# A change to a kernel

A Trainium2 kernel in raw Bass. Each change is traced through the code before it is run; then its result is given, and at the end why.

## The inputs

From the reference program:

~~~python
kernel_name = 'mk_perceiver_d1_seqx_r2_14e91f'
~~~

The reference program's inputs, by name, type and shape:

~~~text
x: float32 [1, 256, 512]
ctx_1024: float32 [1, 25088, 512]
L0_xattn_wi: float32 [512, 64]
L0_xattn_Wo: float32 [1024, 512]
L0_xattn_bo: float32 [512]
L0_attn_qK: float32 [512, 512]
L0_attn_qV: float32 [512, 512]
L0_attn_kK: float32 [512, 512]
L0_attn_kV: float32 [512, 512]
L0_attn_vK: float32 [512, 512]
L0_attn_vV: float32 [512, 512]
L0_attn_pK: float32 [512, 512]
L0_attn_pV: float32 [512, 512]
L0_attn_fK: float32 [2048, 512]
L0_attn_fV: float32 [2048, 512]
L0_ffn_w12: float32 [8, 2048, 512]
L0_ffn_w3: float32 [8, 512, 1024]
L0_ffn_gate_w: float32 [8, 512]
~~~

## The kernel

This version passes the check below. Parts that the changes do not touch are left out, as marked.

~~~python
from contextlib import ExitStack
import concourse.bass as bass
from concourse import mybir
F32 = mybir.dt.float32
F32R = mybir.dt.float32r
ALU = mybir.AluOpType
ACT = mybir.ActivationFunctionType
AX = mybir.AxisListType
P = 128
EPS = 1e-5
BIG = 3.0e38
def perceiver_layer(nc, x, ctxT, wi, Wo, bo, qKT, qV, kKT, kV, vKT, vV, pKT, pV, fKT, fV, w12T, w3T, gateT, out):
    T, C = x.shape
    S = ctxT.shape[1]
    DH = wi.shape[1]
    N = qV.shape[0]
    NF = fV.shape[0]
    E, _, H2 = w12T.shape
    H = H2 // 2
    ST = T // P
    KC = C // P
# ... lines 22 to 26 left out
    D = C // HEADS
# ... lines 28 to 33 left out
    UNIT = KC * N
    SLOTS = 12
    CAP = P
    assert HALF0 == 256 and STEPS % 2 == 0 and ST == 2 and KC == 4 and 2 * DH == P
    PSCALE = float(C) ** -0.5
    HSCALE = float(D) ** -0.5
    XSCALE = float(DH) ** -0.5
    with ExitStack() as ctx:
        def sb(name, shape, dt=F32):
            return ctx.enter_context(nc.sbuf_tensor(name, shape, dt))
        def sem(name):
            return ctx.enter_context(nc.semaphore(name))
# ... lines 46 to 57 stand in the diff
        k_split = w_split[:, 0, 0, :].rearrange("p (h n) -> p h n", h=2)
        v_rows = kv[:, 1, :].rearrange("p (g c) -> p g c", c=P)
        q_hi = hidT[:, 0, 0:2, :].rearrange("p a t -> p (a t)")
        q_lo = hidT[:, 1, 0:2, :].rearrange("p a t -> p (a t)")
        q_full = sb("q_full", [P, T])
        o_acc = sb("o_acc", [P, T])
        wi_sb = sb("wi_sb", [P, KC, DH])
        xres = sb("xres", [P, ST, C])
        hln = sb("hln", [P, ST, C])
        hT = sb("hT", [P, KC, T])
        ident = sb("ident", [P, P])
# ... lines 69 to 71 left out
        diag = sb("diag", [P, ST, P])
        gate_sb = sb("gate_sb", [P, KC, E])
        earlier = sb("earlier", [P, P])
        slot_id = sb("slot_id", [P, P])
        flag = sb("flag", [P, 1], mybir.dt.int32)
# ... lines 77 to 82 stand in the diff
            assert small_used[0] <= 512
            return small[:, a:a + n]
        stats = [tiny(6) for _ in range(ST)]
        mv = tiny(2 * ST).rearrange("p (s c) -> p s c", c=2)
        std = tiny(ST)
# ... lines 88 to 96 left out
        p_max, p_bias, p_sum, p_rsum = {}, {}, {}, {}
# ... lines 98 to 107 left out
        place = tiny(ST * E).rearrange("p (s e) -> p s e", s=ST)
        most = tiny(1)
        route = tiny(ST * E).rearrange("p (s e) -> p s e", s=ST)
# ... lines 111 to 115 left out
        first = tiny(ST)
# ... lines 117 to 119 left out
        FK_SLOTS, FV_SLOTS = (8, 9, 0, 1), (2, 3, 4, 5)
# ... lines 121 to 129 left out
        o_rows = probsT[:].rearrange("p g n -> p (g n)")[:, 1024:2048].rearrange("p (s n) -> p s n", s=ST)
        hp0 = ctx_flat[:, 0:1024].rearrange("p (b c k) -> p b c k", b=2, c=KC)
        hp1 = ctx_flat[:, 1024:3072].rearrange("p (b c k) -> p b c k", b=2, c=KC)
        hpT = ctx_flat[:, 7168:8192].rearrange("p (b k) -> p b k", b=2)
        fE = ctx_flat[:, 0:4096].rearrange("p (s n) -> p s n", s=ST)
# ... lines 135 to 147 stand in the diff
        ctx_in = [sem("ctx_in_even"), sem("ctx_in_odd")]
        unit_first_in = [sem(f"unit_first_in_{i}") for i in range(7)]
        unit_in = [sem(f"unit_in_{i}") for i in range(SLOTS)]
# ... lines 151 to 160 left out
        def ev(name):
            if name not in events:
                events[name] = sem(name)
            return events[name]
        def nth(m, st):
            return ST * "kqvp".index(m) + st + 1
        TURNS = ["xT", "hT", "oT", "fT", "eT"]
        def normed(name, st):
            return {"x": 0, "x1": 2 + st, "h": 3 + st, "f": 6, "e": 8}[name] + st + 1
        part_high, part_low, part_used = sem("part_high"), sem("part_low"), sem("part_used")
# ... lines 171 to 174 left out
        def expert_slots(b):
            return range(6, 12) if b == 0 else range(6)
# ... lines 177 to 179 left out
        def expert_arrived(eng, e, b, i):
            before = 32 if b or i in (1, 2, 3) else 16
            eng.wait_ge(unit_in[expert_slots(b)[i]], 8 * (e - b) + before)
        @block.sync
        def _(sp):
# ... lines 185 to 187 left out
            def load_step(s, b):
                if not isinstance(s, int) or s >= 2:
                    sp.wait_ge(kp_done, s - 1)
                sp.dma_start(ctx_buf[:, b], ctx_cols[:, :, bass.ds(2 * HALF0 + (s - 1) * STEP, STEP)]).then_inc(ctx_in[b], 16)
# ... lines 192 to 213 left out
            def load_expert_unit(e, b, i):
                e_at = bass.ds(e, 1)
                src = w12T[e_at, i * P:(i + 1) * P, :] if i < KC else w3T[e_at, (i - KC) * 4 * P:(i - KC + 1) * 4 * P, :]
# ... lines 217 to 223 left out
            for i in range(6):
                if i == 2:
                    sp.wait_ge(ev("f_out_ready"), ST)
                load_expert_unit(1, 1, i)
            with sp.Fori(2, E - 1, 2) as e:
                for b in range(2):
                    for i in range(6):
                        sp.wait_ge(part_low, 12 * (e - 2 + b) + 2 * i + 2)
# ... lines 232 to 237 left out
        def _(pool):
            pool.memset(ident[:], 0.0).then_inc(memset_done, 1)
# ... lines 240 to 261 left out
            for n, (unit, src) in enumerate((("kK", kKT), ("qK", qKT), ("vK", vKT), ("kV", kV), ("qV", qV), ("vV", vV), ("pK", pKT))):
                if n == 1:
                    pool.wait_ge(wo_in, 16)
                    pool.tensor_tensor(wo_sb[:, 0:4, :], wo_sb[:, 0:4, :], wo_sb[:, 4:8, :], ALU.add).then_inc(ev("wo_summed"), 1)
                    pool.wait_ge(ev("wo_summed"), 1)
                    pool.tensor_tensor(wo_sb[:, 0:2, :], wo_sb[:, 0:2, :], wo_sb[:, 2:4, :], ALU.add).then_inc(ev("wo_summed"), 1)
                    pool.wait_ge(ev("wo_summed"), 2)
                    pool.tensor_tensor(wo_sum, wo_sb[:, 0, :], wo_sb[:, 1, :], ALU.add).then_inc(ev("wo_summed"), 1)
                pool.wait_ge(kp_done, 3 * n + 3)
# ... lines 271 to 276 stand in the diff
                for k in range(KC):
                    for h in range(2):
# ... lines 279 to 294 left out
            def step(s, b, first=False, next_half=HALF):
                half = HALF0 if first else HALF
                nt = half // P
                slot = 0 if first else b
# ... lines 299 to 347 left out
                    turn_probs(g)
                    pv(g - 1)
# ... lines 350 to 357 stand in the diff
                        last = pe.transpose(banks[st][:, k * P:(k + 1) * P], src[:, st, k * P:(k + 1) * P], ident[:])
                    last.then_inc(ev("rows_turned"), 1)
            SB = [score_banks[:, i, :] for i in range(4)]
# ... lines 361 to 365 left out
            pe.wait_ge(ev("hT_done"), 2 * (TURNS.index("xT") + 1))
# ... lines 367 to 391 left out
            for st in range(ST):
                pe.matmul(SB[st], o_acc[:, st * P:(st + 1) * P], wo_dup, start=True, stop=True).then_inc(ev("xattn_ready"), 1)
            def attn_arrived(unit):
                slot = unit_slot[unit]
                pe.wait_ge(unit_in[slot] if unit == "pV" else unit_first_in[slot], 16)
            def key_scores(m, st, bk):
                pe.wait_ge(ev("hT_done"), ST * TURNS.index("oT" if m == "p" else "hT") + st + 1)
                for k in range(KC):
                    last = pe.matmul(bk, hT[:, k, st * P:(st + 1) * P], key_sb[m][:, k, :], start=(k == 0), stop=(k == KC - 1))
                last.then_inc(ev("key_scores"), 1)
            def turn_key_probs(m, st, bk):
                for n in range(NT):
                    last = pe.transpose(bk[:, n * P:(n + 1) * P], E_sb[m][:, st, n * P:(n + 1) * P], ident[:])
# ... lines 405 to 411 stand in the diff
                i = 2 * "kqv".index(m) + st
                key_scores(m, st, B[i])
# ... lines 414 to 421 left out
            def features_out(m, banks):
# ... lines 423 to 425 left out
                for c in range(KC):
                    for n in range(NT):
                        last = pe.matmul(banks[c // 2][:, (c % 2) * T:(c % 2 + 1) * T], val_sb[m][:, n, c * P:(c + 1) * P],
# ... lines 429 to 434 stand in the diff
            scores_of("q", 1)
            turns_of("k", 1)
# ... lines 437 to 451 left out
            def head_scores(r):
                rows = slice(D * r, D * (r + 1))
# ... lines 454 to 466 left out
            def head_turn(i):
# ... lines 468 to 475 left out
                pe.transpose(bk[:, 2 * P:3 * P], hp1[:, r % 2, c, P:2 * P], ident[:]).then_inc(ev("head_turned"), 1)
# ... lines 477 to 507 left out
            for st in range(ST):
                if st:
                    turns_of("p", st)
                pe.wait_ge(ev("key_probsT"), nth("p", st))
                for n in range(NT):
# ... lines 513 to 545 stand in the diff
            for st in range(ST):
                for k in range(KC):
                    last = pe.matmul(T6[:, st * E:(st + 1) * E], hT[:, k, st * P:(st + 1) * P], gate_sb[:, k, :],
# ... lines 549 to 585 left out
                        down(j - 1)
                down(HT - 1)
# ... lines 588 to 608 stand in the diff
                    pe.wait_ge(part_low, 12 * e + i + 1)
                    w = w_split[:, i % 4]
                    for n, (lhs, part) in enumerate(((x_hi, 0), (x_hi, 1), (x_lo, 0))):
                        for h in range(2):
                            last = pe.matmul(SB[2 * half + h], lhs[:, k, :], w[:, part, 512 * h:512 * (h + 1)],
                                             start=(k == 0 and n == 0), stop=(k == KC - 1 and n == 2))
                    last.then_inc(part_used, 1)
                def turn_hidden(half):
                    pe.wait_ge(ev("hid_made"), 2 * e + half + 1)
                    if not (first and half == 0):
                        pe.wait_ge(ev("hidT_low"), 2 * e + half)
# ... lines 620 to 637 stand in the diff
                        for n, (a, part) in enumerate(((0, 0), (0, 1), (1, 0))):
                            last = pe.matmul(y_b, hidT[:, a, j, :], w[:, part, jj, :], start=(j == 0 and n == 0),
                                             stop=(j == HT - 1 and n == 2))
                    last.then_inc(part_used, 1)
# ... lines 642 to 656 stand in the diff
                    sparse_expert(e, 0)
                    sparse_expert(e + 1, 1)
                sparse_expert(E - 2, 0)
                sparse_expert(E - 1, 1, last_one=True)
# ... lines 661 to 668 left out
        def _(act):
            def k_high(s, half):
                for h in range(2):
                    rows = slice(DH * h, DH * (h + 1))
                    act.activation(k_split[rows, h, 0:half], kp_bank[rows, 0:half], ACT.Copy).then_inc(k_hi_done, 1)
            def k_copy(half):
                act.activation(k_full[:, 0:half], kp_bank[:, 0:half], ACT.Copy).then_inc(k_full_done, 1)
            def turn_out(slot, dst, n):
                act.activation(dst, turn_bank[slot][:, 0:n], ACT.Copy).then_inc(turn_out_act, 1)
            def step(s, b, first=False, next_half=HALF):
                half = HALF0 if first else HALF
                nt = half // P
                slot = 0 if first else b
# ... lines 682 to 691 left out
                if not first:
                    act.wait_ge(delta_ready, s)
                    act.activation(fade, neg_delta, ACT.Exp).then_inc(fade_ready, 1)
# ... lines 695 to 703 left out
            def layer_norm_std(name, st):
                act.wait_ge(ev("ln_var"), normed(name, st))
                act.activation(std[:, st:st + 1], mv[:, st, 1:2], ACT.Sqrt, bias=eps_col).then_inc(ev("ln_std"), 1)
            def hT_out(name, banks, tiles=range(ST)):
                for st in tiles:
                    act.wait_ge(ev("rows_turned"), ST * TURNS.index(name) + st + 1)
                    act.activation(hT[:, :, st * P:(st + 1) * P], banks[st].rearrange("p (k t) -> p k t", k=KC),
                                   ACT.Copy).then_inc(ev("hT_done"), 1)
            SB = [score_banks[:, i, :] for i in range(4)]
            T6, T7 = bank[2], bank[3]
# ... lines 714 to 722 left out
            act.activation(q_hi, turn_bank[0][:, 0:T], ACT.Copy, scale=XSCALE).then_inc(ev("q_high"), 1)
            act.activation(q_full[:], turn_bank[0][:, 0:T], ACT.Copy).then_inc(ev("q_split"), 1)
# ... lines 725 to 729 left out
            step(LAST, 0, next_half=0)
            for st in range(ST):
# ... lines 732 to 737 stand in the diff
                               accum_out=p_sum[m][:, st:st + 1]).then_inc(ev("key_exp"), 1)
            def probsT_out(m, st):
                act.wait_ge(ev("key_turned"), nth(m, st))
                act.activation(ET_sb[m][:, :, st * P:(st + 1) * P], (T6, T7)[st][:].rearrange("p (n t) -> p n t", n=NT),
                               ACT.Copy).then_inc(ev("key_probsT"), 1)
# ... lines 743 to 753 left out
            act.activation(kh[:, 0:2, :].rearrange("p c t -> p (c t)"), B[0], ACT.Copy).then_inc(ev("kh_done"), 1)
# ... lines 755 to 757 left out
            act.activation(qh[:, 0:2, :].rearrange("p c t -> p (c t)"), B[2], ACT.Copy).then_inc(ev("qh_done"), 1)
            def head_turn_out(i):
# ... lines 760 to 762 left out
                act.activation(hpT[:, i % 2, 0:3 * P], (T6, T7)[i % 2][:, 0:3 * P], ACT.Copy).then_inc(ev("head_turn_out"), 1)
# ... lines 764 to 779 left out
            soft_exp("p", 1, B[1])
            probsT_out("p", 1)
# ... lines 782 to 803 stand in the diff
                for j in range(HT):
                    g = HT * e + j
                    act.wait_ge(h12_ready, g + 1)
                    if not isinstance(e, int) or g >= 4:
# ... lines 808 to 820 stand in the diff
                               ACT.Copy).then_inc(ev("xg_high"), 2)
            def sparse_expert(e, b, last_one=False):
                def silu(half):
                    act.wait_ge(part_used, 12 * e + 7 + half)
                    act.activation(sil_g[:, half, :], SB[2 * half], ACT.Silu).then_inc(silu_ready, 1)
                def hidden_high(half):
# ... lines 827 to 860 stand in the diff
                    sparse_expert(e, 0)
                    sparse_expert(e + 1, 1)
                sparse_expert(E - 2, 0)
                sparse_expert(E - 1, 1, last_one=True)
# ... lines 865 to 869 left out
        def _(dve):
            dve_steps = ev("dve_steps")
            count = [0]
            def then(ins):
                count[0] += 1
                ins.then_inc(dve_steps, 1)
                dve.wait_ge(dve_steps, count[0])
            def layer_norm(name, src, st, dst=hln):
# ... lines 878 to 882 left out
                dve.tensor_scalar(dst[:, st, :], src[:, st, :], mv[:, st, 0:1], rstd[:, st:st + 1],
                                  ALU.subtract, ALU.mult).then_inc(ev("ln_done"), 1)
            def k_low(h, s, half):
                rows, other = slice(DH * h, DH * (h + 1)), slice(DH * (1 - h), DH * (2 - h))
                dve.wait_ge(k_hi_done, 2 * s + h + 1)
                dve.tensor_tensor(k_split[other, h, 0:half], k_full[rows, 0:half], k_split[rows, h, 0:half].bitcast(F32),
                                  ALU.subtract).then_inc(k_lo_done, 1)
            def turn_out(slot, dst):
                dve.tensor_copy(dst, turn_bank[slot][:]).then_inc(turn_out_dve, 1)
            def maxima(s, b, half, first=False):
                for st in range(ST):
                    dve.wait_ge(scores_ready, 2 * s + st + 1)
                    tile_max = (neg_max[b] if first else neg_chunk)[:, st:st + 1]
                    dve.tensor_reduce(tile_max, score_banks[:, 2 * st:2 * st + 2, 0:half], AX.XY, ALU.max,
                                      negate=True).then_inc(max_ready if first else chunk_max, 1)
# ... lines 898 to 901 left out
            def fade_diagonal(s):
                dve.wait_ge(fade_ready, s)
                for st in range(ST):
                    dve.tensor_scalar(diag[:, st, :], ident[:], fade[:, st:st + 1], None, ALU.mult).then_inc(diag_ready, 1)
            def step(s, b, first=False, next_half=HALF):
                half = HALF0 if first else HALF
                nt = half // P
                slot = 0 if first else b
# ... lines 910 to 927 left out
                if next_half:
                    maxima(s + 1, 1 - b, next_half)
                    dve.wait_ge(max_ready, 2 * s + 4)
                    dve.tensor_tensor(neg_delta, neg_max[1 - b], neg_max[b], ALU.subtract).then_inc(delta_ready, 1)
                dve.wait_ge(o_ready, s + 1)
                if first:
                    dve.tensor_copy(o_acc[:], of_bank[:, 0:T]).then_inc(o_added, 1)
                else:
                    dve.wait_ge(o_added, s)
                    dve.tensor_tensor(o_acc[:], o_acc[:], of_bank[:, T:2 * T], ALU.mult).then_inc(o_faded, 1)
                    dve.wait_ge(o_faded, s)
                    dve.tensor_tensor(o_acc[:], o_acc[:], of_bank[:, 0:T], ALU.add).then_inc(o_added, 1)
                if next_half:
                    fade_diagonal(s + 1)
            SB = [score_banks[:, i, :] for i in range(4)]
            T6, T7 = bank[2], bank[3]
# ... lines 944 to 951 left out
            dve.scalar_tensor_tensor(out=q_lo, in0=turn_bank[0][:, 0:T], scalar=XSCALE, in1=q_hi.bitcast(F32),
                                     op0=ALU.mult, op1=ALU.subtract).then_inc(ev("q_split"), 1)
# ... lines 954 to 967 left out
            for st in range(ST):
                dve.wait_ge(ev("xattn_ready"), ST + st + 1)
                then(dve.scalar_tensor_tensor(out=xres[:, st, :], in0=SB[st], scalar=rdenom[:, st:st + 1], in1=xres[:, st, :],
                                              op0=ALU.mult, op1=ALU.add))
# ... lines 972 to 977 stand in the diff
                dve.tensor_scalar(p_bias[m][:, st:st + 1], p_max[m][:, st:st + 1], -PSCALE, None, ALU.mult).then_inc(ev("key_bias"), 1)
            def soft_norm(m, st):
                dve.wait_ge(ev("key_exp"), nth(m, st))
                then(dve.reciprocal(p_rsum[m][:, st:st + 1], p_sum[m][:, st:st + 1]))
                if m in "kq":
                    dve.tensor_scalar(E_sb[m][:, st, :], E_sb[m][:, st, :], p_rsum[m][:, st:st + 1], None, ALU.mult).then_inc(ev("key_normed"), 1)
# ... lines 984 to 993 left out
            for st in range(ST):
                dve.wait_ge(ev("v_out_ready"), st + 1)
                dve.tensor_scalar(vh[:, st, :], B[4 + st], p_rsum["v"][:, st:st + 1], None, ALU.mult).then_inc(ev("vh_done"), 1)
            def head_softmax(r):
# ... lines 998 to 1002 left out
                dve.tensor_tensor(hp0[:, r % 2], B[0].rearrange("p (c k) -> p c k", c=KC),
                                  causal[:, 1:2, :].broadcast_to([P, KC, P]), ALU.add).then_inc(ev("head_masked"), 1)
                for half in range(2):
                    dve.wait_ge(ev("head_scores"), 3 * r + 2 + half)
                    dve.tensor_tensor(hp1[:, r % 2, 2 * half:2 * half + 2, :], B[1 + half].rearrange("p (c k) -> p c k", c=2),
                                      causal[:].rearrange("p b k -> p (b k)").unsqueeze(1).broadcast_to([P, 2, T]),
                                      ALU.add).then_inc(ev("head_masked"), 1)
                dve.wait_ge(ev("head_masked"), 3 * r + 3)
                dve.tensor_reduce(h_max[:, r, 0, :], hp0[:, r % 2], AX.X, ALU.max).then_inc(ev("head_max"), 1)
                dve.tensor_reduce(h_max[:, r, 1, :], hp1[:, r % 2], AX.X, ALU.max).then_inc(ev("head_max"), 1)
                for half in range(2):
                    dve.wait_ge(ev("head_max"), 2 * r + 1 + half)
                    dve.tensor_scalar(h_bias[:, r, half, :], h_max[:, r, half, :], -HSCALE, None, ALU.mult).then_inc(ev("head_bias"), 1)
            def head_rows(r):
# ... lines 1017 to 1021 left out
                for st in range(ST):
                    ins = dve.tensor_tensor(dst[:, st], ob[:, st], h_rsum[:, r, st, :].unsqueeze(2).broadcast_to([P, KC, D]), ALU.mult)
# ... lines 1024 to 1037 left out
            for st in range(ST):
                dve.wait_ge(ev("p_out_ready"), st + 1)
                then(dve.scalar_tensor_tensor(out=h0[:, st, :], in0=B[2 + st], scalar=p_rsum["p"][:, st:st + 1],
                                              in1=h0[:, st, :], op0=ALU.mult, op1=ALU.add))
                layer_norm("f", h0, st)
# ... lines 1043 to 1054 stand in the diff
                then(dve.reciprocal(p_rsum["f"][:, st:st + 1], p_sum["f"][:, st:st + 1]))
            def feed_forward_turns(st):
                for n4 in range(1, 4, 2):
                    dve.wait_ge(ev("f_turned"), 4 * st + n4 + 1)
                    dve.wait_ge(ev("f_probsT"), 4 * st + n4)
                    dve.tensor_copy(fET[:, st, 4 * n4:4 * n4 + 4, :].rearrange("p n t -> p (n t)"), fb[st][n4]).then_inc(ev("f_probsT"), 1)
            def feed_forward_out(st):
                dve.wait_ge(ev("f_out_ready"), st + 1)
# ... lines 1063 to 1071 stand in the diff
            dve.wait_ge(ev("logits_ready"), 1)
            dve.wait_ge(ids_done, E + 2)
            dve.tensor_copy(logits, T6[:, 0:ST * E].rearrange("p (s e) -> p s e", s=ST)).then_inc(ev("logits_taken"), 1)
# ... lines 1075 to 1078 left out
            src = logits
            for n in range(2):
# ... lines 1081 to 1085 left out
                if n == 0:
                    then(dve.scalar_tensor_tensor(out=rest, in0=hot[0], scalar=-BIG, in1=logits, op0=ALU.mult, op1=ALU.add))
                    src = rest
            dve.tensor_tensor(chosen, hot[0], hot[1], ALU.add).then_inc(ev("chosen_ready"), 1)
            dve.tensor_tensor(gap, top[1], top[0], ALU.subtract).then_inc(ev("gap_ready"), 1)
# ... lines 1091 to 1100 left out
            dve.tensor_scalar(flag[:], most, float(CAP), None, ALU.is_gt).then_inc(ev("flag_ready"), 1)
            dve.wait_ge(ev("flag_ready"), 1)
            crowded = dve.value_load(flag[0:1, 0:1], min_val=0, max_val=1)
            def gate_hidden(e):
                for j in range(HT):
                    g = HT * e + j
                    dve.wait_ge(silu_ready, g + 1)
                    dve.tensor_tensor(hid[:, j, :], sil[:, j % 4, :], SB[j % 4][:, T:2 * T], ALU.mult).then_inc(hid_ready, 1)
            def add_expert(e, b, col):
                dve.wait_ge(y_ready, e + 1)
                for st in range(ST):
                    if st or not isinstance(e, int) or e:
                        dve.wait_ge(ev("x_added"), 2 * e + st)
                    last = dve.scalar_tensor_tensor(out=xres[:, st, :], in0=bank[2 * b + st][:], scalar=col[:, st, :],
                                                    in1=xres[:, st, :], op0=ALU.mult, op1=ALU.add)
                    last.then_inc(ev("x_added"), 1)
# ... lines 1117 to 1130 stand in the diff
                    dve.wait_ge(part_used, 12 * e + 7 + half)
                    dve.tensor_tensor(hid_rows[:, half, :], sil_g[:, half, :], SB[2 * half + 1], ALU.mult).then_inc(ev("hid_made"), 1)
                def hidden_low(half):
                    dve.wait_ge(ev("hidT_high"), 2 * e + half + 1)
                    hi, lo = (hidT[:, part, 4 * half:4 * half + 4, :].rearrange("p j t -> p (j t)") for part in range(2))
                    dve.tensor_tensor(lo, turn_b, hi.bitcast(F32), ALU.subtract).then_inc(ev("hidT_low"), 1)
# ... lines 1137 to 1174 stand in the diff
                    sparse_expert(e, 0)
                    sparse_expert(e + 1, 1)
                sparse_expert(E - 2, 0)
                sparse_expert(E - 1, 1, last_one=True)
                dve.wait_ge(ev("scattered"), E)
                for st in range(ST):
# ... lines 1181 to 1186 stand in the diff
                with dve.Fori(2, E - 1, 2) as e:
                    for b in range(2):
                        gate_hidden(e + b)
                        add_expert(e + b, b, route[:, :, bass.ds(e + b, 1)])
def kernel(x, ctx_1024, L0_xattn_wi, L0_xattn_Wo, L0_xattn_bo, L0_attn_qK, L0_attn_qV, L0_attn_kK, L0_attn_kV,
# ... lines 1192 to 1210 left out
    T, C = laid["x"].shape
# ... lines 1212 to 1215 left out
~~~

## The check

Each version is built for the chip and then run in the instruction-level simulator with its race detector on. The run must end, and the outputs must be finite and agree with the reference within bounds. A version can fail by a data race, a semaphore race, a deadlock, NaN or inf, wrong values, a read of memory that it has not written, or a refusal by the build. The simulator fills memory that was never written with NaN and refuses most reads of bytes that still belong to an earlier tile. The race detector takes semaphore waits and drains, with what follows from them, as order. Queue order serves between TensorE's matmuls and transposes, except in the row-tile case below; on another engine it does not order a compute instruction's write after an earlier compute instruction's read, whatever the distance. It also counts as data races, when nothing orders them, two engines on one PSUM bank and 32-partition quadrant, reads included; two matmuls from different row tiles of one tiling mode into one bank and quadrant; and two Pool instructions in which different Q7 cores both read or both write the same 16 partitions, the cores being counted from each operand's start partition. A wait on an engine's compute instruction covers its earlier compute instructions. Most reads of SBUF or PSUM bytes last written under another tensor's name are refused, padding included.

## Change 1, to the kernel above

~~~diff
--- before.py
+++ after.py
@@ -46,12 +46,17 @@
         bank = [ctx.enter_context(nc.psum_tensor(f"bank{i}", [P, 512], F32))[:] for i in range(4)]
         score_banks = ctx.enter_context(nc.psum_tensor("score_banks", [P, 4, 512], F32))
         kp_bank, turn_bank, of_bank = bank[0], bank[1:3], bank[3]
+        def here():
+            return (nc.sbuf_base + 31) // 32 * 32
+        arena_at = here()
         arena = sb("arena", [P, SLOTS + 2, UNIT])
         ctx_buf = arena[:, SLOTS - 2:SLOTS + 2, :].rearrange("p (b h) (k t) -> p b (h k) t", b=2, t=STEP)
         w_split = sb("w_split", [P, 4, 2, UNIT // 2], F32R)
         xg = sb("xg", [P, 2, KC, 2 * P], F32R)
         hidT = sb("hidT", [P, 2, HT, P], F32R)
+        probs_at = here()
         probs = sb("probs", [P, ST, STEP])
+        probsT_at = here()
         probsT = sb("probsT", [P, 4, 512])
         kv = sb("kv", [P, 2, HALF])
         k_full = kv[:, 0, :]
@@ -77,6 +82,8 @@
         h0 = kv[:]
         small = sb("small", [P, 512])
         small_used = [0]
+        def over(name, at, shape):
+            return nc.alloc_sbuf_tensor_at(name, shape, F32R, offset=at)
         def tiny(n):
             a = small_used[0]
             small_used[0] += n
@@ -135,13 +142,17 @@
         fET = ctx_flat[:, 4096:8192].rearrange("p (s n t) -> p s n t", s=ST, t=P)
         hid = ctx_flat[:, 4096:6144].rearrange("p (j t) -> p j t", t=T)
         sil = ctx_flat[:, 6144:7168].rearrange("p (b t) -> p b t", t=T)
-        sel = probs[:].rearrange("p s (e j) -> p s e j", j=CAP)
-        selT = probsT[:].rearrange("p g n -> p (g n)").rearrange("p (e s t) -> p e s t", e=E, s=ST)
-        sel_w = arena[:, SLOTS, :].rearrange("p (s e j) -> p s e j", s=ST, e=E)
+        sel = over("sel", probs_at, [P, ST, E, CAP])[:]
+        selT = over("selT", probsT_at, [P, 2, ST, P])[:]
+        sel_now = over("sel_now", probsT_at + 2048, [P, ST, 2, CAP])[:]
+        row_hi = over("row_hi", arena_at + 4 * SLOTS * UNIT, [P, ST, C])[:]
+        row_lo = over("row_lo", arena_at + 4 * (SLOTS * UNIT + ST * C), [P, ST, C])[:]
         sil_g = arena[:, SLOTS + 1, 0:1024].rearrange("p (a n) -> p a n", a=2)
         hid_rows = arena[:, SLOTS + 1, 1024:2048].rearrange("p (a n) -> p a n", a=2)
-        y_rows = [kv[:, 0, :], kv[:, 1, :]]
-        selT_now = [q_full[:].rearrange("p (s t) -> p s t", s=ST), o_acc[:].rearrange("p (s t) -> p s t", s=ST)]
+        y_hi = over("y_hi", probsT_at + 4096, [P, C])[:]
+        y_lo = over("y_lo", probsT_at + 6144, [P, C])[:]
+        route_split = sb("route_split", [P, ST, E, 2], F32R)
+        place_weight = tiny(2)
         f_part = tiny(ST * 4).rearrange("p (s n) -> p s n", s=ST)
         f_max = tiny(ST * 4).rearrange("p (s n) -> p s n", s=ST)
         x_in, wi_in, wo_in, bo_in, gate_in = (sem(n) for n in ("x_in", "wi_in", "wo_in", "bo_in", "gate_in"))
@@ -271,6 +282,10 @@
                 slot = unit_slot[unit]
                 pool.dma_start(arena[:, slot, :].rearrange("p (k n) -> p k n", n=src.shape[-1]),
                                src.rearrange("(k p) n -> p k n", p=P)).then_inc(unit_first_in[slot], 16)
+            for st in range(ST):
+                pool.wait_ge(ev("rows_high"), st + 1)
+                pool.tensor_tensor(row_lo[:, st, :], hln[:, st, :], row_hi[:, st, :].bitcast(F32),
+                                   ALU.subtract).then_inc(ev("rows_low"), 1)
         @block.tensor
         def _(pe):
             def kp(s, b, half):
@@ -350,8 +365,8 @@
                 if next_half:
                     scores(s + 1, 0, next_half)
                 pv(nt - 1)
-            def turn_rows(src, banks, name=None):
-                for st in range(ST):
+            def turn_rows(src, banks, name=None, tiles=range(ST)):
+                for st in tiles:
                     if name:
                         pe.wait_ge(ev("ln_done"), normed(name, st))
                     for k in range(KC):
@@ -405,7 +420,7 @@
                 last.then_inc(ev("key_turned"), 1)
             T6, T7 = bank[2], bank[3]
             B = SB + [bank[0], bank[1]]
-            turn_rows(hln, [T6, T7], "h")
+            turn_rows(hln, [T6, T7], "h", [0])
             def scores_of(m, st):
                 if st == 0:
                     attn_arrived(m + "K")
@@ -429,6 +444,7 @@
                                          ET_sb[m][:, n, :], start=(n == 0), stop=(n == NT - 1))
                 last.then_inc(ev(f"{m}_out_ready"), 1)
             scores_of("k", 0)
+            turn_rows(hln, [T6, T7], "h", [1])
             scores_of("k", 1)
             scores_of("q", 0)
             turns_of("k", 0)
@@ -513,33 +529,44 @@
                     last = pe.matmul(B[2 + st], ET_sb["p"][:, n, st * P:(st + 1) * P], val_sb["p"][:, n, :],
                                      start=(n == 0), stop=(n == NT - 1))
                 last.then_inc(ev("p_out_ready"), 1)
-            turn_rows(hln, [T6, T7], "f")
-            for slot in FK_SLOTS:
-                pe.wait_ge(unit_in[slot], 16)
+            turn_rows(hln, [T6, T7], "f", [0])
             FB = [SB, bank]
-            for st in range(ST):
-                pe.wait_ge(ev("hT_done"), ST * TURNS.index("fT") + st + 1)
-                for n4 in range(4):
-                    for k in range(KC):
-                        last = pe.matmul(FB[st][n4], hT[:, k, st * P:(st + 1) * P],
-                                         arena[:, FK_SLOTS[k], 512 * n4:512 * (n4 + 1)], start=(k == 0), stop=(k == KC - 1))
-                    last.then_inc(ev("f_scores"), 1)
-            for st in range(ST):
+            def f_scores(st, n4):
+                if n4 == 0:
+                    pe.wait_ge(ev("hT_done"), ST * TURNS.index("fT") + st + 1)
+                for k in range(KC):
+                    last = pe.matmul(FB[st][n4], hT[:, k, st * P:(st + 1) * P],
+                                     arena[:, FK_SLOTS[k], 512 * n4:512 * (n4 + 1)], start=(k == 0), stop=(k == KC - 1))
+                last.then_inc(ev("f_scores"), 1)
+            def f_turn(st):
                 for n in range(NFT):
                     if n % 4 == 0:
                         pe.wait_ge(ev("f_exp"), 4 * st + n // 4 + 1)
                     last = pe.transpose(FB[st][n // 4][:, (n % 4) * P:(n % 4 + 1) * P], fE[:, st, n * P:(n + 1) * P], ident[:])
                     if n % 4 == 3:
                         last.then_inc(ev("f_turned"), 1)
-                if st == 0:
-                    for slot in FV_SLOTS:
-                        pe.wait_ge(unit_in[slot], 16)
+            def f_out(st):
                 for n in range(NFT):
                     if n % 4 == 0:
                         pe.wait_ge(ev("f_probsT"), 4 * st + n // 4 + 1)
                     last = pe.matmul(FB[0][st], fET[:, st, n, :], arena[:, FV_SLOTS[n // 4], (n % 4) * C:(n % 4 + 1) * C],
                                      start=(n == 0), stop=(n == NFT - 1))
                 last.then_inc(ev("f_out_ready"), 1)
+            for slot in FK_SLOTS:
+                pe.wait_ge(unit_in[slot], 16)
+            for n4 in range(4):
+                f_scores(0, n4)
+            turn_rows(hln, [T6, T7], "f", [1])
+            f_scores(1, 0)
+            f_scores(1, 1)
+            f_turn(0)
+            f_scores(1, 2)
+            f_scores(1, 3)
+            for slot in FV_SLOTS:
+                pe.wait_ge(unit_in[slot], 16)
+            f_out(0)
+            f_turn(1)
+            f_out(1)
             turn_rows(hln, [T6, T7], "e")
             pe.wait_ge(ev("hT_done"), 2 * (TURNS.index("eT") + 1))
             pe.wait_ge(gate_in, 16)
@@ -588,21 +615,34 @@
             turn_b, y_b, acc_b = bank[0], bank[1], bank[2:4]
             def gather(e):
                 for k in range(KC):
+                    for part, rows in enumerate((row_hi, row_lo)):
+                        for st in range(ST):
+                            last = pe.matmul(SB[2 * part + k // 2][:, (k % 2) * 2 * CAP:(k % 2 + 1) * 2 * CAP],
+                                             rows[:, st, k * P:(k + 1) * P],
+                                             sel[:, st, bass.ds(e, 2), :].rearrange("p e j -> p (e j)"),
+                                             start=(st == 0), stop=(st == ST - 1))
+                last.then_inc(ev("gathered"), 2)
+            def turn_sel(e):
+                pe.wait_ge(ev("sel_staged"), e + 2)
+                for j in range(2):
                     for st in range(ST):
-                        last = pe.matmul(SB[k // 2][:, (k % 2) * 2 * CAP:(k % 2 + 1) * 2 * CAP], hln[:, st, k * P:(k + 1) * P],
-                                         sel[:, st, bass.ds(e, 2), :].rearrange("p e j -> p (e j)"),
+                        pe.transpose(SB[0][:, (ST * j + st) * P:(ST * j + st + 1) * P], sel_now[:, st, j, :].bitcast(F32), ident[:])
+                        last = pe.matmul(SB[1][:, 2 * j:2 * j + 2], sel_now[:, st, j, :],
+                                         route_split[:, st, bass.ds(e + j, 1), :].rearrange("p e a -> p (e a)"),
                                          start=(st == 0), stop=(st == ST - 1))
-                last.then_inc(ev("gathered"), 2)
+                last.then_inc(ev("sel_turned"), 2)
             def scatter(e, b, start=False, stop=False):
-                pe.wait_ge(ev("y_out"), e + 1)
-                pe.wait_ge(ev("selT_staged"), e + 1)
+                pe.wait_ge(ev("y_low"), e + 1)
                 for st in range(ST):
-                    last = pe.matmul(acc_b[st], selT_now[b][:, st, :], y_rows[b], start=start, stop=stop)
+                    pe.matmul(acc_b[st], selT[:, b, st, :], y_hi, start=start, stop=False)
+                    last = pe.matmul(acc_b[st], selT[:, b, st, :], y_lo, start=False, stop=stop)
                 last.then_inc(ev("scattered"), 1)
             def sparse_expert(e, b, first=False, last_one=False):
+                pe.wait_ge(ev("xg_high"), e - b + 2)
                 pe.wait_ge(ev("xg_low"), e - b + 2)
-                if not first:
-                    pe.wait_ge(ev("hid_made"), 2 * e)
+                if b:
+                    pe.wait_ge(ev("selT_out"), e + 1)
+                    pe.wait_ge(ev("weights_ready"), e + 1)
                 x_hi, x_lo = (xg[:, part, :, b * CAP:(b + 1) * CAP] for part in range(2))
                 for i in range(2 * KC):
                     k, half = i // 2, i % 2
@@ -620,18 +660,23 @@
                     for c in range(4):
                         last = pe.transpose(turn_b[:, c * P:(c + 1) * P], hid_rows[:, half, c * P:(c + 1) * P], ident[:])
                     last.then_inc(ev("hid_turned"), 1)
-                turn_hidden(0)
                 if not first:
                     scatter(e - 1, 1 - b, start=isinstance(e, int) and e == 1)
+                turn_hidden(0)
+                pe.wait_ge(ev("hid_made"), 2 * e + 2)
+                if b == 0:
+                    if first:
+                        pe.wait_ge(ev("route_parts"), 1)
+                    turn_sel(e)
+                elif not last_one:
+                    if isinstance(e, int) and e == 1:
+                        pe.wait_ge(ev("sel_ready"), 2)
+                    gather(e + 1)
                 turn_hidden(1)
-                if b == 1 and not last_one:
-                    gather(e + 1)
                 for i in range(2 * KC, 12):
                     pe.wait_ge(part_low, 12 * e + i + 1)
                     if i % 2 == 0:
                         pe.wait_ge(ev("hidT_low"), 2 * e + (i - 8) // 2 + 1)
-                    if i == 8 and not first:
-                        pe.wait_ge(ev("y_out"), e)
                     w = w_split[:, i % 4].rearrange("p a (j n) -> p a j n", n=C)
                     for jj in range(2):
                         j = 2 * (i - 8) + jj
@@ -642,15 +687,9 @@
             pe.wait_ge(ev("flag_ready"), 1)
             crowded = pe.value_load(flag[0:1, 0:1], min_val=0, max_val=1)
             with pe.If(crowded < 1):
+                pe.wait_ge(ev("rows_low"), ST)
                 pe.wait_ge(ev("sel_ready"), 1)
                 gather(0)
-                pe.wait_ge(ev("sel_ready"), 3)
-                for g in range(4):
-                    for c in range(4):
-                        e, st = (4 * g + c) // ST, c % ST
-                        last = pe.transpose(bank[g][:, c * P:(c + 1) * P], sel_w[:, st, e, :], ident[:])
-                    last.then_inc(ev("sel_turned"), 1)
-                pe.wait_ge(ev("selT_out"), 4)
                 sparse_expert(0, 0, first=True)
                 sparse_expert(1, 1)
                 with pe.Fori(2, E - 3, 2) as e:
@@ -732,6 +771,13 @@
                 layer_norm_std("x1", st)
                 layer_norm_std("h", st)
                 hT_out("hT", (T6, T7), [st])
+            def high(e, b, i):
+                if i % 2 == 0:
+                    expert_arrived(act, e, b, i // 2)
+                if not isinstance(e, int) or e or i >= 4:
+                    act.wait_ge(part_used, 12 * e + i - 3)
+                raw = arena[:, expert_slots(b)[i // 2], (i % 2) * 1024:(i % 2 + 1) * 1024]
+                act.activation(w_split[:, i % 4, 0, :], raw, ACT.Copy).then_inc(part_high, 1)
             def soft_exp(m, st, src):
                 act.wait_ge(ev("key_bias"), nth(m, st))
                 act.activation(E_sb[m][:, st, :], src, ACT.Exp, bias=p_bias[m][:, st:st + 1], scale=PSCALE,
@@ -782,22 +828,26 @@
             for st in range(ST):
                 layer_norm_std("f", st)
             hT_out("fT", (T6, T7))
+            fb = (SB, [b[:] for b in bank])
             for st in range(ST):
                 act.wait_ge(ev("f_bias"), st + 1)
-                fb = (SB, [b[:] for b in bank])[st]
                 for n4 in range(4):
-                    act.activation(fE[:, st, n4 * 512:(n4 + 1) * 512], fb[n4], ACT.Exp, bias=p_bias["f"][:, st:st + 1],
+                    act.activation(fE[:, st, n4 * 512:(n4 + 1) * 512], fb[st][n4], ACT.Exp, bias=p_bias["f"][:, st:st + 1],
                                    scale=PSCALE, accum_out=f_part[:, st, n4:n4 + 1]).then_inc(ev("f_exp"), 1)
-            for st in range(ST):
-                fb = (SB, [b[:] for b in bank])[st]
                 for n4 in range(0, 4, 2):
                     act.wait_ge(ev("f_turned"), 4 * st + n4 + 1)
                     if n4 or st:
                         act.wait_ge(ev("f_probsT"), 4 * st + n4)
-                    act.activation(fET[:, st, 4 * n4:4 * n4 + 4, :].rearrange("p n t -> p (n t)"), fb[n4], ACT.Copy).then_inc(ev("f_probsT"), 1)
+                    act.activation(fET[:, st, 4 * n4:4 * n4 + 4, :].rearrange("p n t -> p (n t)"), fb[st][n4], ACT.Copy).then_inc(ev("f_probsT"), 1)
+            for i in range(4):
+                high(0, 0, i)
             for st in range(ST):
                 layer_norm_std("e", st)
             hT_out("eT", (T6, T7))
+            for st in range(ST):
+                act.wait_ge(ev("ln_done"), normed("e", st))
+                act.wait_ge(ev("f_out_ready"), ST)
+                act.activation(row_hi[:, st, :], hln[:, st, :], ACT.Copy).then_inc(ev("rows_high"), 1)
             act.wait_ge(ev("gap_ready"), 1)
             act.activation(second, gap, ACT.Exp).then_inc(ev("second_ready"), 1)
             def dense_expert(e):
@@ -808,13 +858,6 @@
                         act.wait_ge(hid_ready, g - 3)
                     act.activation(sil[:, j % 4, :], SB[j % 4][:, 0:T], ACT.Silu).then_inc(silu_ready, 1)
             turn_b, y_b = bank[0], bank[1]
-            def high(e, b, i):
-                if i % 2 == 0:
-                    expert_arrived(act, e, b, i // 2)
-                if not isinstance(e, int) or e or i >= 4:
-                    act.wait_ge(part_used, 12 * e + i - 3)
-                raw = arena[:, expert_slots(b)[i // 2], (i % 2) * 1024:(i % 2 + 1) * 1024]
-                act.activation(w_split[:, i % 4, 0, :], raw, ACT.Copy).then_inc(part_high, 1)
             def gathered_high(e):
                 act.wait_ge(ev("gathered"), e + 2)
                 act.activation(xg[:, 0].rearrange("p k t -> p (k t)"), score_banks[:, 0:2, :].rearrange("p a n -> p (a n)"),
@@ -827,34 +870,34 @@
                     act.wait_ge(ev("hid_turned"), 2 * e + half + 1)
                     act.activation(hidT[:, 0, 4 * half:4 * half + 4, :].rearrange("p j t -> p (j t)"), turn_b,
                                    ACT.Copy).then_inc(ev("hidT_high"), 1)
+                if b == 0:
+                    act.wait_ge(ev("sel_ready"), 1 if isinstance(e, int) and e == 0 else 2)
+                    if not isinstance(e, int) or e:
+                        act.wait_ge(ev("sel_turned"), e)
+                    act.activation(sel_now, sel[:, :, bass.ds(e, 2), :].bitcast(F32), ACT.Copy).then_inc(ev("sel_staged"), 2)
                 for i in range(4, 10):
                     high(e, b, i)
                 silu(0)
-                high(e, b, 10)
                 silu(1)
                 hidden_high(0)
+                high(e, b, 10)
+                hidden_high(1)
                 high(e, b, 11)
-                hidden_high(1)
-                if b == 1 and not last_one:
+                if b == 0:
+                    act.wait_ge(ev("sel_turned"), e + 2)
+                    act.activation(selT.rearrange("p e s t -> p (e s t)"), SB[0], ACT.Copy).then_inc(ev("selT_out"), 2)
+                elif not last_one:
                     gathered_high(e + 1)
                 if not last_one:
                     for i in range(4):
                         high(e + 1, 1 - b, i)
                 act.wait_ge(part_used, 12 * e + 12)
-                act.activation(y_rows[b], y_b, ACT.Copy).then_inc(ev("y_out"), 1)
-                act.activation(selT_now[b].rearrange("p s t -> p (s t)"),
-                               selT[:, bass.ds(e, 1), :, :].rearrange("p e s t -> p (e s t)"),
-                               ACT.Copy).then_inc(ev("selT_staged"), 1)
+                act.wait_ge(ev("weights_ready"), e - b + 2)
+                act.activation(y_hi, y_b, ACT.Copy, scale=place_weight[:, b:b + 1]).then_inc(ev("y_high"), 1)
             act.wait_ge(ev("flag_ready"), 1)
             crowded = act.value_load(flag[0:1, 0:1], min_val=0, max_val=1)
             with act.If(crowded < 1):
-                for i in range(4):
-                    high(0, 0, i)
                 gathered_high(0)
-                for g in range(0, 4, 2):
-                    act.wait_ge(ev("sel_turned"), g + 1)
-                    act.activation(selT[:, 2 * g:2 * g + 2].rearrange("p e s t -> p (e s t)"), bank[g],
-                                   ACT.Copy).then_inc(ev("selT_out"), 1)
                 sparse_expert(0, 0)
                 sparse_expert(1, 1)
                 with act.Fori(2, E - 3, 2) as e:
@@ -972,6 +1015,10 @@
                 layer_norm("x1", xres, st, h0)
                 dve.wait_ge(ev("ln_done"), normed("x1", st))
                 layer_norm("h", h0, st)
+            def low_part(e, b, i):
+                dve.wait_ge(part_high, 12 * e + i + 1)
+                raw = arena[:, expert_slots(b)[i // 2], (i % 2) * 1024:(i % 2 + 1) * 1024]
+                return dve.tensor_tensor(w_split[:, i % 4, 1, :], raw, w_split[:, i % 4, 0, :].bitcast(F32), ALU.subtract)
             def soft_max(m, st, src):
                 dve.wait_ge(ev("key_scores"), nth(m, st))
                 then(dve.tensor_reduce(p_max[m][:, st:st + 1], src, AX.X, ALU.max))
@@ -1043,12 +1090,12 @@
             for st in range(ST):
                 then(dve.tensor_tensor(xres[:, st, :], xres[:, st, :], h0[:, st, :], ALU.add))
             fb = (SB, [b[:] for b in bank])
-            for st in range(ST):
-                for n4 in range(4):
-                    dve.wait_ge(ev("f_scores"), 4 * st + n4 + 1)
-                    then(dve.tensor_reduce(f_max[:, st, n4:n4 + 1], fb[st][n4], AX.X, ALU.max))
-                then(dve.tensor_reduce(p_max["f"][:, st:st + 1], f_max[:, st, :], AX.X, ALU.max))
-                dve.tensor_scalar(p_bias["f"][:, st:st + 1], p_max["f"][:, st:st + 1], -PSCALE, None, ALU.mult).then_inc(ev("f_bias"), 1)
+            def f_maximum(st, n4):
+                dve.wait_ge(ev("f_scores"), 4 * st + n4 + 1)
+                then(dve.tensor_reduce(f_max[:, st, n4:n4 + 1], fb[st][n4], AX.X, ALU.max))
+                if n4 == 3:
+                    then(dve.tensor_reduce(p_max["f"][:, st:st + 1], f_max[:, st, :], AX.X, ALU.max))
+                    dve.tensor_scalar(p_bias["f"][:, st:st + 1], p_max["f"][:, st:st + 1], -PSCALE, None, ALU.mult).then_inc(ev("f_bias"), 1)
             def feed_forward_sum(st):
                 dve.wait_ge(ev("f_exp"), 4 * st + 4)
                 then(dve.tensor_reduce(p_sum["f"][:, st:st + 1], f_part[:, st, :], AX.X, ALU.add))
@@ -1063,9 +1110,17 @@
                 then(dve.scalar_tensor_tensor(out=xres[:, st, :], in0=fb[0][st], scalar=p_rsum["f"][:, st:st + 1],
                                               in1=xres[:, st, :], op0=ALU.mult, op1=ALU.add))
                 layer_norm("e", xres, st)
+            for n4 in range(4):
+                f_maximum(0, n4)
+            f_maximum(1, 0)
+            f_maximum(1, 1)
             feed_forward_turns(0)
-            feed_forward_sum(0)
-            feed_forward_sum(1)
+            f_maximum(1, 2)
+            f_maximum(1, 3)
+            for st in range(ST):
+                feed_forward_sum(st)
+            for i in range(4):
+                then(low_part(0, 0, i))
             feed_forward_turns(1)
             feed_forward_out(0)
             feed_forward_out(1)
@@ -1117,14 +1172,11 @@
                 dve.memset(most, 0.0).then_inc(part_low, 12)
             turn_b = bank[0]
             def low(e, b, i):
-                dve.wait_ge(part_high, 12 * e + i + 1)
-                raw = arena[:, expert_slots(b)[i // 2], (i % 2) * 1024:(i % 2 + 1) * 1024]
-                dve.tensor_tensor(w_split[:, i % 4, 1, :], raw, w_split[:, i % 4, 0, :].bitcast(F32),
-                                  ALU.subtract).then_inc(part_low, 1)
+                low_part(e, b, i).then_inc(part_low, 1)
             def gathered_low(e):
-                dve.wait_ge(ev("xg_high"), e + 2)
-                dve.tensor_tensor(xg[:, 1].rearrange("p k t -> p (k t)"), score_banks[:, 0:2, :].rearrange("p a n -> p (a n)"),
-                                  xg[:, 0].rearrange("p k t -> p (k t)").bitcast(F32), ALU.subtract).then_inc(ev("xg_low"), 2)
+                dve.wait_ge(ev("gathered"), e + 2)
+                dve.tensor_copy(xg[:, 1].rearrange("p k t -> p (k t)"),
+                                score_banks[:, 2:4, :].rearrange("p a n -> p (a n)")).then_inc(ev("xg_low"), 2)
             def sparse_expert(e, b, last_one=False):
                 def gate(half):
                     dve.wait_ge(silu_ready, 2 * e + half + 1)
@@ -1137,38 +1189,45 @@
                 for i in range(4, 10):
                     low(e, b, i)
                 gate(0)
-                low(e, b, 10)
                 gate(1)
                 hidden_low(0)
+                low(e, b, 10)
+                hidden_low(1)
                 low(e, b, 11)
-                hidden_low(1)
-                if b == 1 and not last_one:
+                if b == 0:
+                    dve.wait_ge(ev("sel_turned"), e + 2)
+                    dve.tensor_reduce(place_weight, SB[1][:, 0:4].rearrange("p (j a) -> p j a", a=2), AX.X,
+                                      ALU.add).then_inc(ev("weights_ready"), 2)
+                elif not last_one:
                     gathered_low(e + 1)
                 if not last_one:
                     for i in range(4):
                         low(e + 1, 1 - b, i)
+                dve.wait_ge(ev("y_high"), e + 1)
+                if b == 0:
+                    dve.wait_ge(ev("weights_ready"), e + 2)
+                dve.scalar_tensor_tensor(out=y_lo, in0=bank[1][:], scalar=place_weight[:, b:b + 1], in1=y_hi.bitcast(F32),
+                                         op0=ALU.mult, op1=ALU.subtract).then_inc(ev("y_low"), 1)
             with dve.If(crowded < 1):
                 dve.scalar_tensor_tensor(out=place, in0=chosen, scalar=-1000.0, in1=counts[:, 0:2, :], op0=ALU.mult,
                                          op1=ALU.add).then_inc(ev("placed"), 1)
                 dve.wait_ge(ev("placed"), 1)
                 dve.tensor_scalar(place, place, 1000.0, None, ALU.add).then_inc(ev("placed"), 1)
                 dve.wait_ge(ev("placed"), 2)
-                for e in range(E):
+                def select(e):
                     for st in range(ST):
                         last = dve.tensor_scalar(sel[:, st, e, :], slot_id[:], place[:, st, e:e + 1], None, ALU.is_equal)
-                    if e in (1, E - 1):
-                        last.then_inc(ev("sel_ready"), 1)
-                for e in range(E):
-                    for st in range(ST):
-                        last = dve.tensor_scalar(sel_w[:, st, e, :], slot_id[:], place[:, st, e:e + 1], route[:, st, e:e + 1],
-                                                 ALU.is_equal, ALU.mult)
+                    return last
+                select(0)
+                select(1).then_inc(ev("sel_ready"), 1)
+                dve.memset(most, 0.0).then_inc(part_low, 4)
+                then(dve.tensor_copy(route_split[:, :, :, 0], route))
+                dve.tensor_tensor(route_split[:, :, :, 1], route, route_split[:, :, :, 0].bitcast(F32),
+                                  ALU.subtract).then_inc(ev("route_parts"), 1)
+                gathered_low(0)
+                for e in range(2, E):
+                    last = select(e)
                 last.then_inc(ev("sel_ready"), 1)
-                for i in range(4):
-                    low(0, 0, i)
-                gathered_low(0)
-                for g in range(1, 4, 2):
-                    dve.wait_ge(ev("sel_turned"), g + 1)
-                    dve.tensor_copy(selT[:, 2 * g:2 * g + 2].rearrange("p e s t -> p (e s t)"), bank[g]).then_inc(ev("selT_out"), 1)
                 sparse_expert(0, 0)
                 sparse_expert(1, 1)
                 with dve.Fori(2, E - 3, 2) as e:
@@ -1181,6 +1240,7 @@
                     dve.tensor_tensor(xres[:, st, :], xres[:, st, :], bank[2 + st], ALU.add).then_inc(
                         ev("x_added"), ST * (E - 1) + 1 if st == 0 else 1)
             with dve.Else():
+                dve.wait_ge(ev("rows_low"), ST)
                 for e in range(2):
                     gate_hidden(e)
                     add_expert(e, e, route[:, :, e:e + 1])
~~~

### Trace

1. Hunks in diff order.
   - Allocation: `over(...)` lays `sel` on probs, `selT`, `sel_now`, `y_hi`, `y_lo` on probsT, and `row_hi`, `row_lo` on arena slot 12. `route_split` and `place_weight` are new.
   - Pool: two `row_lo` subtractions, waiting `rows_high`, incrementing `rows_low`.
   - PE: `turn_rows` takes `tiles`; the "h" turns are split. The feed-forward is reordered into `f_scores`, `f_turn`, `f_out`.
   - PE experts: split `gather`, new `turn_sel`, two-part `scatter`, changed waits.
   - ACT: `high` is defined earlier. The exp and copy loops are merged per `st`, `high(0, 0, i)` is hoisted, and `row_hi`, `sel_now`, `selT`, `y_hi` writes are added.
   - DVE: `low_part` and `f_maximum` are defined. The feed-forward is interleaved, with four `low_part(0, 0, i)` before `feed_forward_turns(1)`; `place_weight`, `y_lo` and `select` follow.

2. Overlays. Does `row_hi` land on live bytes? `fET = ctx_flat[:, 4096:8192]` begins at slot 12, because `ctx_buf` begins at slot 10 and the assert gives `KC == 4`; with `N` = 512 a slot is 2048 words. `row_hi` takes words 0 to 1023 of slot 12 and `row_lo` words 1024 to 2047. ACT writes `row_hi` after `act.wait_ge(ev("f_out_ready"), ST)`, which follows the last `f_out` read of `fET`. In the dense branch `hid` covers slot 12, and its DVE writer first waits `rows_low` at `ST`. That closes both sides.

3. Pool operands. `pool.tensor_tensor(row_lo..., hln..., row_hi...)` uses SBUF only, so the Trainium skill's rule in the PSUM page against GpSimd on PSUM is met. Each tile waits for `rows_high` at `st + 1`; the bytes of `row_hi` are written under that name first.

4. The "h" split. ACT performs `x1`, `h` and `hT_out` for each `st`, so `hT_done` for tile 0 needs only tile 0's turn. `scores_of("k", 1)` reaches `key_scores`, which waits tile 1. PE issues the second turn between these two, so no wait precedes its producer.

5. The "f" split. PE now runs `f_scores(0, 3)` into SB[3] after only tile 0's turn. DVE reads `B[3]` for `p_out` tile 1. Can the matmul overtake that read? The score waits `hT_done` for tile 0. ACT gives it only after `for st in range(ST): layer_norm_std("f", st)`, and its second trip waits for `ln_var` of tile 1, which follows DVE's `B[3]` read and its `then`. The chain covers bank SB[3].

6. Banks of the second score tile. `f_scores(1, 2)` and `f_scores(1, 3)` write bank[2] and bank[3], which are T6 and T7. `f_scores(1, 0)` waited for `hT_done` of tile 1, so ACT has emptied both. `f_turn(0)` writes SB[n4] only after `f_exp` reaches n4 + 1; ACT has read the scores, and DVE's maxima came before `f_bias`. Clean.

7. First trips of the feed-forward.
   - PE: f_scores(0, 0..3), turn tile 1, f_scores(1, 0..1), f_turn(0), f_scores(1, 2..3), f_out(0), f_turn(1), f_out(1).
   - DVE: f_maximum(0, 0..3), f_maximum(1, 0..1), turns(0), f_maximum(1, 2..3), sums, four `low_part`, turns(1).
   - ACT, `st` = 0: four exps bring `f_exp` to 4. Copy n4 = 0 raises `f_probsT` to 1. DVE's n4 = 1 waits 1 and raises it to 2. ACT's n4 = 2 waits 2 and raises it to 3; DVE's n4 = 3 raises it to 4.
   - `f_out(0)` then runs. ACT enters `st` = 1 after `f_bias` reaches 2, which comes from `f_maximum(1, 3)`. That is before the sums on DVE, so it is reached.

8. Second trip. ACT's four exps bring `f_exp` to 8, so `feed_forward_sum(1)`, which waits 4 + 4 = 8, passes. PE's `f_turn(1)` brings `f_turned` to 8. ACT's n4 = 0 waits `f_turned` 5 and `f_probsT` 4, and raises `f_probsT` to 5. ACT's n4 = 2 now executes `act.wait_ge(ev("f_probsT"), 4 * st + n4)`, that is 6.

9. Who gives the sixth increment? The increments in tile 1 are ACT n4 = 0 (5), DVE n4 = 1 (6), ACT n4 = 2 (7), DVE n4 = 3 (8). The sixth is in `feed_forward_turns(1)`, which DVE issues only after `for i in range(4): then(low_part(0, 0, i))`.

10. What does that loop wait for? `low_part(0, 0, 0)` begins `dve.wait_ge(part_high, 12 * e + i + 1)`, value 1. The printed increment of `part_high` is in `high`, and the first call is ACT's `for i in range(4): high(0, 0, i)`, after the whole `st` loop. ACT is still inside that loop at the wait for 6. Each queue is in order, so neither wait can be bypassed.

11. Could another increment free it? `f_probsT` is raised only by these ACT and DVE copies. `part_high` has no other printed increment, and an increment by a left-out line before the router would spoil the count that `low` uses. PE is stuck too: `f_out(1)` passes n = 0 at `f_probsT` 5 and waits for 6 at n = 4. The cycle is ACT (f_probsT ≥ 6) on DVE, and DVE (part_high ≥ 1) on ACT.

12. Remaining places, briefly. `high(0, 0, i)` itself would find slots 6 and 7, which are outside FK_SLOTS and FV_SLOTS. The first four `w_split` parts are credited later by `dve.memset(most, 0.0).then_inc(part_low, 4)`. `y_lo` reads one PSUM tensor. The expert loop is never reached.

13. Weighing. The overlay and bank questions close on named waits. The cycle of steps 8 to 10 does not depend on timing: it is met on every schedule, in the feed-forward, before the router and the experts. The forecast is a hang with `f_probsT` at 5 and `part_high` at 0.

Verdict before the run: it deadlocks (chance of passing: 3 in 100).

### Result

The version deadlocked.

~~~text
DeadlockException: Deadlock detected!
simulate(): machine quiescent with 53 timeline(s) still parked — deadlock:
  core 0 I-1140: parked on SemWait { wait: SyncWait { sync_type: semaphore, id: 195, ant_name: Some("f_probsT"), wait_mode: sem_ge_imm, wait_value: Some(6), wait_reg: None }, receive_overhead_ns: 29 }
  core 0 I-122: parked on SemWait { wait: SyncWait { sync_type: semaphore, id: 167, ant_name: Some("f_out_ready"), wait_mode: sem_ge_imm, wait_value: Some(2), wait_reg: None }, receive_overhead_ns: 0 }
  core 0 I-2778: parked on SemWait { wait: SyncWait { sync_type: semaphore, id: 195, ant_name: Some("f_probsT"), wait_mode: sem_ge_imm, wait_value: Some(6), wait_reg: None }, receive_overhead_ns: 8 }
[cut]
~~~

## Trying a fix

Steps 8 to 11 found it: the `f_probsT` waits for 6 in the message are the ones of ACT's copy and PE's `f_out(1)`, and `f_out_ready` 2 stays short behind them. A repair must issue `feed_forward_turns(1)` before `low_part` waits for `part_high`. The message is cut.

~~~diff
--- before.py
+++ after.py
@@ -1120,7 +1120,7 @@
             for st in range(ST):
                 feed_forward_sum(st)
+            feed_forward_turns(1)
             for i in range(4):
                 then(low_part(0, 0, i))
-            feed_forward_turns(1)
             feed_forward_out(0)
             feed_forward_out(1)
~~~

DVE now gives the sixth and eighth `f_probsT` increments before it waits for `part_high`; ACT can leave its loop and call `high(0, 0, i)`, which the low parts then follow. No count or allocation changes. The risk lies in the left-out loads of slots 6 and 7 and in the expert code, which the deadlock hid. Its printed waits on `sel_turned`, `selT_out`, `weights_ready` and `y_low` appear to close, so a pass is likely. Chance of passing: 87 in 100.

The patched version passed the check.

The run confirms that the version now ends in the simulator with correct values; it was not run on a chip. The patch cures the fault with the same instructions and counts. It gives up only the place of the four low parts ahead of `feed_forward_turns(1)`; they still precede `feed_forward_out(0)`. The sentence before the patch that a repair must issue `feed_forward_turns(1)` first was too strict. Moving ACT's four `high(0, 0, i)` ahead of tile 1's copies would also break the printed cycle, if the left-out loads of slots 6 and 7 allow it. The forecast's guess about the left-out loads held in this run.

## Why change 1 failed

The rule comes from the code: each engine reaches its waits in its own program order. Before the change `high(0, 0, i)` and `low(0, 0, i)` stood in the `crowded < 1` branches, after the feed-forward, so no `part_high` wait lay among the alternating `f_probsT` copies. A chip would hang as well: the hang page of the Trainium skill lists unsatisfiable semaphore waits as a cause (not run).

The trace in hindsight. The forecast was right. Steps 8 to 10 decided it, and they hold. Step 2 rested on the definition of `ctx_flat`, which is left out, though slot 10 and the 8192 words fit. Step 11 argued about left-out increments of `part_high`; the deadlock, with the pass once this order alone was changed, shows that too few came to release the low parts. `part_high` at 0 stays likely, since no wait on it is printed in the message. The pass of the patched version bears out steps 2 to 6 for the simulator only, and only where they concern code that ran. The value of `crowded` is not printed, so the pass does not show which of the two expert branches ran, and the remark of step 2 on `hid` rests on the printed code alone.

To carry over. When work that one engine hands to another is moved to a place where the two already wait on each other, place both ends of the new handoff in each engine's order, and check that its producer comes before the first wait that needs the consumer's later increments.
